# A change to a kernel

A Trainium2 kernel in raw Bass. Each change is traced through the code before it is run; then its result is given, and at the end why.

## The inputs

The reference program's inputs, by name, type and shape:

~~~text
L0_attn_x: float32 [4, 512, 128]
L0_attn_w_qkv: float32 [384, 128]
L0_attn_b_qkv: float32 [384]
L0_attn_w_out: float32 [128, 128]
L0_attn_b_out: float32 [128]
L0_ffn_Wg: float32 [128, 8]
L0_ffn_W1: float32 [8, 128, 256]
L0_ffn_b1: float32 [8, 256]
L0_ffn_W2: float32 [8, 256, 128]
L0_ffn_b2: float32 [8, 128]
L0_c: float32 [4, 128]
L0_wmod: float32 [128, 768]
L1_attn_Wq: float32 [128, 128]
L1_attn_Wk: float32 [128, 128]
L1_attn_Wv: float32 [128, 128]
L1_attn_Wo: float32 [128, 128]
L1_attn_bo: float32 [128]
L1_attn_betas: float32 [1, 4, 1, 1]
L1_attn_mem: float32 [4, 32, 32]
L1_attn_z: float32 [4, 32, 1]
L1_ffn_Wqkv: float32 [6, 128, 3072]
L1_ffn_q_scale: float32 [6, 64]
L1_ffn_k_scale: float32 [6, 64]
L1_ffn_Wo: float32 [6, 1024, 128]
L1_ffn_ln_g: float32 [6, 128]
L1_ffn_ln_b: float32 [6, 128]
L1_ffn_W1: float32 [6, 128, 682]
L1_ffn_b1: float32 [6, 682]
L1_ffn_W2: float32 [6, 341, 128]
L1_ffn_b2: float32 [6, 128]
L1_c: float32 [4, 128]
L1_wmod: float32 [128, 768]
~~~

## The kernel

This version passes the check below. Parts that the changes do not touch are left out, as marked.

~~~python
import math
from contextlib import ExitStack
import numpy as np
import concourse.bass as bass
from concourse import mybir
F32 = mybir.dt.float32
F32R = mybir.dt.float32r
BF16 = mybir.dt.bfloat16
ALU = mybir.AluOpType
ACT = mybir.ActivationFunctionType
AX = mybir.AxisListType
P = 128
B = 4
S = 512
T = S // P
EPS = 1e-5
BIG = -1e30
# ... lines 18 to 20 left out
DEPTH, HL, DL, WIN = 6, 16, 64, 32
INNER = HL * DL
PAIRS = HL // 2
DI = int(P * 4 * 2 / 3)
CH = [(0, P), (P, P), (2 * P, DI - 2 * P)]
FFC = len(CH)
GW = 32
G = P // GW
# ... lines 29 to 31 left out
def shape_constants():
# ... lines 33 to 36 left out
    alibi = np.where(d <= 0, d, BIG).astype(f)
    causal = np.where(d <= 0, 0.0, BIG).astype(f)
# ... lines 39 to 42 left out
    first = ok & ~((p[:, None] < WIN) & (j < WIN))
    wmask = np.stack([np.where(ok, 0.0, BIG), np.where(first, 0.0, BIG)], 1).astype(f)
    half = np.arange(0, DL, 2, dtype=f)
# ... lines 46 to 50 left out
    power = (t - S // 2) / f(WIN // 2)
# ... lines 52 to 63 left out
class Chain:
    def __init__(self, eng, sem, base=0):
        self.eng, self.sem, self.base, self.n = eng, sem, base, 0
# ... lines 67 to 69 left out
    def mark(self, ins):
        ins.then_inc(self.sem, 1)
        self.n += 1
    def settle(self):
        self.eng.wait_ge(self.sem, self.base + self.n)
DVE_A = 64
def build(nc, ins, out):
    ctx = ExitStack()
# ... lines 78 to 89 stand in the diff
        rot = sb("rot", [P, 4, T, DL])
        rev = sb("rev", [P, T, NE])
# ... lines 92 to 100 left out
        cw = sb("cw", [P, 3, 2, B])
        modT = sb("modT", [P, B, NMOD])
        gsgn = sb("gsgn", [P, B, NMOD])
        gneg = sb("gneg", [P, B, NMOD])
# ... lines 105 to 111 stand in the diff
        qks = sb("qks", [P, 2, DEPTH, DL])
        lcol = sb("lcol", [P, DEPTH, 9])
        lcur = sb("lcur", [P, 9])
        rtab = sb("rtab", [P, 4, T, DL])
# ... lines 116 to 128 stand in the diff
        Qm = nc.alloc_sbuf_tensor_at("Qm", [P, 2, S], F32R, offset=slab_at + 8 * G * S)
        ARENA = 27504
        arena = sb("arena", [P, ARENA])
        class Area:
            def __init__(self):
                self.at = 0
# ... lines 135 to 169 left out
        wmod = setup.take(2, 6 * P)
        rt = a.take(12, T * NE)
# ... lines 172 to 178 stand in the diff
        ss = a.take(2, 2 * HL).rearrange("p k (h u) -> p k h u", u=2)
        rr = a.take(2, HL)
        Vt = a.take(T, INNER)
        qT = a.take(PAIRS, P)
        kT = a.take(PAIRS, WIN + S)
# ... lines 184 to 191 left out
        fa = a.take(FFC, S)
        V2 = slab[:, 0:G * INNER].rearrange("p (b w f) -> p b w f", b=2, w=G)
        On = slab[:, G * INNER:(G + 1) * INNER]
        pj = ctx.enter_context(nc.psum_tensor("pj", [P, 2, S], F32))
        tr = ctx.enter_context(nc.psum_tensor("tr", [P, 2, S], F32))
        sc = ctx.enter_context(nc.psum_tensor("sc", [P, 2, S], F32))
        oo = ctx.enter_context(nc.psum_tensor("oo", [P, 2, S], F32))
# ... lines 199 to 204 left out
        ld_q, ld_k, ld_v, ld_wo, ld_ff = sem("ld_q"), sem("ld_k"), sem("ld_v"), sem("ld_wo"), sem("ld_ff")
        st_out = sem("st_out")
        dve_c, pool_c = sem("dve_c"), sem("pool_c")
        zeroed, passed = sem("zeroed"), sem("passed")
# ... lines 209 to 225 left out
        lg_mm, lg_sub, lg_exp, routed, s_tr, s_ev = (
            sem("lg_mm"), sem("lg_sub"), sem("lg_exp"), sem("routed"), sem("s_tr"), sem("s_ev"))
# ... lines 228 to 234 stand in the diff
            sem("qk_tr"), sem("qk_cp"), sem("sc_mm"), sem("t_sub"), sem("e_exp"), sem("ri_ok"))
        e_tr, on_ok, on_tr = sem("e_tr"), sem("on_ok"), sem("on_tr")
        v2_in = (sem("v2_even"), sem("v2_odd"))
        pt_cp, o_mm, o_cp, wo_mm, y_att, xs_f = (
            sem("pt_cp"), sem("o_mm"), sem("o_cp"), sem("wo_mm"), sem("y_att"), sem("xs_f"))
        w1_mm, gelu_ev, ff_ev, w2_mm, y_ff = (
            sem("w1_mm"), sem("gelu_ev"), sem("ff_ev"), sem("w2_mm"), sem("y_ff"))
        lnb_in, lnb_var, lnb_rstd, lnb_norm, lnb_back, lnb_out = (
            sem("lnb_in"), sem("lnb_var"), sem("lnb_rstd"), sem("lnb_norm"), sem("lnb_back"), sem("lnb_out"))
        wmask_ok = sem("wmask_ok")
        lc_ok = sem("lc_ok")
# ... lines 246 to 250 left out
        LNB = (lnb_in, lnb_var, lnb_rstd, lnb_norm, lnb_back, lnb_out, lnb_bn, lnb_ag)
        LNA_BANKS = [(tr[:, 0], tr[:, 1]) if i in (0, 7) else (sc[:, 1], oo[:, 1]) if i in (3, 4)
# ... lines 253 to 258 stand in the diff
                eng.wait_ge(s_, v_)
        def apart(eng):
            eng.sem_inc(passed, 1)
        block = ctx.enter_context(nc.Block())
        N_CONST = []
# ... lines 264 to 288 stand in the diff
                sp.dma_start(dst, src, allow_slow_non_contiguous=True).then_inc((ld_const, ld_late)[late], 16)
                N_CONST.append(late)
            load(ident[:, :], ins["ident"])
# ... lines 292 to 299 left out
            sp.wait_ge(zeroed, 1)
            for j in range(2):
                for c in range(3):
                    load(bst[c * GW:(c + 1) * GW, 0, j, :],
                         ins["L0_attn_b_qkv"][j * P:(j + 1) * P].rearrange("(g r) -> r g", g=G))
            load(bv[:, :], ins["L0_attn_b_qkv"][2 * P:3 * P].partition_broadcast(P))
# ... lines 306 to 312 stand in the diff
                sp.dma_start(xtok, x_v[bass.ds(b, 1)].rearrange("a p t k -> (a p) t k")).then_inc(ld_x, 16)
            load_x(0)
            load(wg[:, :], ins["L0_ffn_Wg"], 1)
            load(mw1, ins["L0_ffn_W1"].rearrange("e k h -> k e h"), 1)
            load(mw2, ins["L0_ffn_W2"].rearrange("e (c k) n -> k e c n", c=2), 1)
            for c in range(2):
                load(mb1[:, :, c], ins["L0_ffn_b1"][:, c * P:(c + 1) * P].rearrange("e k -> k e"), 1)
# ... lines 320 to 326 stand in the diff
                load(memz[h * D1:(h + 1) * D1, P + h:P + h + 1], ins["L1_attn_z"][h], 1)
            load(wmask[:, :, :], ins["wmask"], 1)
            load(rot[:, :, :, :], ins["rot"], 1)
# ... lines 330 to 333 left out
            for k, (o, n) in enumerate(CH):
                for part_ in range(2):
                    load(lcol[0:n, :, 3 + 3 * part_ + k],
                         ins["L1_ffn_b1"][:, part_ * DI + o:part_ * DI + o + n].rearrange("l k -> k l"), 1)
# ... lines 338 to 350 stand in the diff
                sp.dma_start(wo[:, :, :], w_v[bass.ds(l, 1)].rearrange("a k p n -> (a k) p n")
                             ).then_inc(ld_wo, 16)
            def ff_weights(l):
                wait(sp, w2_mm, l * B)
                apart(sp)
                sp.dma_start(w1[:, :], ins["L1_ffn_W1"][bass.ds(l, 1)].rearrange("a k n -> (a k) n")
                             ).then_inc(ld_ff, 16)
                for k, (o, n) in enumerate(CH):
                    sp.dma_start(w2[0:n, k, :],
                                 ins["L1_ffn_W2"][bass.ds(l, 1), o:o + n, :].rearrange("a k n -> (a k) n")
                                 ).then_inc(ld_ff, 16)
            def windows(g, t):
                sp.wait_ge(v_cp, g * 2 + 2)
                apart(sp)
                wait(sp, o_mm, g - 1)
                apart(sp)
                for u in range(2):
                    f = slice(u * S, (u + 1) * S)
                    for w in range(1, G):
                        sp.dma_start(V2[u * DL:(u + 1) * DL, t % 2, w, :],
                                     Vt[(w - 1) * WIN:(w + 1) * WIN, t, f]).then_inc(v2_in[t % 2], 16)
                    sp.dma_start(V2[u * DL + WIN:(u + 1) * DL, t % 2, 0, :], Vt[0:WIN, t, f]
                                 ).then_inc(v2_in[t % 2], 16)
                    if t > 0:
# ... lines 375 to 391 stand in the diff
            run_slots(sp, slot)
            out_v = out.rearrange("b (t p) k -> b p t k", p=P)
            with sp.Fori(0, B) as b:
                sp.wait_ge(f_cp, b + 1)
                sp.dma_start(out_v[bass.ds(b, 1)].rearrange("a p t k -> (a p) t k"), xn[:, :, :]
                             ).then_inc(st_out, 16)
            sp.wait_ge(st_out, 16 * B)
# ... lines 399 to 404 left out
        def _(pe):
            def mm(o, l, r, start=True, stop=True, **k):
                return nc.tensor.matmul(o, l, r, start=start, stop=stop, **k)
            def tp(o, i):
                return nc.tensor.transpose(o, i, ident[0:i.shape[0], 0:i.shape[0]])
            def norm_in(sems, bank, src):
                for t in range(T):
                    last = tp(bank[:, t * P:(t + 1) * P], src[:, t * P:(t + 1) * P])
                last.then_inc(sems[0], 1)
            def norm_back(sems, bank, k):
                pe.wait_ge(sems[3], k + 1)
                for t in range(T):
                    last = tp(bank[:, t * P:(t + 1) * P], xn[:, t, :])
                last.then_inc(sems[4], 1)
# ... lines 419 to 579 left out
            def project(g, t, c):
                if c < 2:
# ... lines 582 to 588 stand in the diff
                    pr = 4 * (j % 2) + u
                    last = tp(tr[:, j % 2, u * P:(u + 1) * P], ra[:, t % 2, j // 2, pr * P:(pr + 1) * P])
# ... lines 591 to 596 left out
            def turn_out(g, j):
                pe.wait_ge(on_ok, g + 1)
# ... lines 599 to 602 left out
            def window_scores(g, t, u):
                pe.wait_ge(qk_cp, g * 4 + 4)
                wait(pe, t_sub, g)
# ... lines 606 to 616 left out
            def values(n, g, t):
# ... lines 618 to 620 left out
                wait(pe, on_ok, g)
# ... lines 622 to 630 left out
            def ff_up(m, k):
                o, w = CH[k]
# ... lines 633 to 651 stand in the diff
                    for j in range(2):
                        if c_:
                            pe.wait_ge(qk_cp, g * 4 - 4 + j + 1)
                        else:
                            pe.wait_ge(o_cp, g * 2 - 6 + j + 1)
                        turn_probs(g - 2, j)
                def turn_q():
                    for j in range(2):
                        if isinstance(g, int) and g == 2:
                            pe.wait_ge(qk_cp, 2 + j + 1)
                        wait(pe, o_cp, g * 2 - 6 + j + 1)
                        turn(g - 1, t - 1, j)
                def turn_k():
                    for j in range(2):
                        if d_:
                            pe.wait_ge(pt_cp, g * 2 - 4 + j + 1)
                        else:
                            pe.wait_ge(qk_cp, g * 4 - 4 + j + 1)
                        turn(g - 1, t - 1, 2 + j)
                def out_():
                    for j in range(2):
                        if c_:
# ... lines 674 to 752 stand in the diff
            with pe.Fori(0, B) as b:
                pe.wait_ge(x_fin, b + 1)
# ... lines 755 to 759 left out
        def _(ve):
            v = nc.vector
            def ln_stats(sems, bank, k):
                ve.wait_ge(sems[0], k + 1)
                for t in range(T):
                    last = v.bn_stats(stats[:, t, :], bank[:, t * P:(t + 1) * P])
                last.then_inc(sems[6], 1)
                ve.wait_ge(sems[6], k + 1)
                apart(ve)
                for t in range(T):
                    last = v.bn_aggr(mv[:, t, :], stats[:, t, :])
                last.then_inc(sems[7], 1)
                ve.wait_ge(sems[7], k + 1)
                v.tensor_scalar(rstd[:, :], mv[:, :, 1], EPS, None, ALU.add).then_inc(sems[1], 1)
            def ln_apply(sems, bank, k):
                ve.wait_ge(sems[2], k + 1)
                for t in range(T):
                    last = v.tensor_scalar(xn[:, t, :], bank[:, t * P:(t + 1) * P], mv[:, t, 0:1],
                                           rstd[:, t:t + 1], ALU.subtract, ALU.mult)
                last.then_inc(sems[3], 1)
# ... lines 780 to 1012 left out
            def clamp(g, k):
                ve.wait_ge(ss_ok, g * 4 + 2 * k + 2)
                wait(ve, qk_rdy, g * 2 - 2 + k + 1)
                apart(ve)
                v.tensor_reduce(rr[:, k, :], ss[:, k, :, :], AX.X, ALU.max).then_inc(r_ok, 1)
            def soft1(g):
# ... lines 1019 to 1022 left out
                v.tensor_tensor(Tm.rearrange("p (a u) b -> p u a b", u=2),
                                sc[:, :, :].rearrange("p u (a b) -> p u a b", b=2 * WIN),
                                mx.rearrange("p (u a) -> p u a", u=2).unsqueeze(3)
                                .broadcast_to([P, 2, PAIRS, 2 * WIN]), ALU.subtract).then_inc(t_sub, 1)
            def soft2(g):
                ve.wait_ge(e_exp, g + 1)
                v.tensor_reduce(sm, Ex, AX.X, ALU.add).then_inc(sm_ok, 1)
                ve.wait_ge(sm_ok, g + 1)
                v.reciprocal(ri, sm).then_inc(ri_ok, 1)
            def weighted(g):
                ve.wait_ge(ri_ok, g + 1)
                wait(ve, on_tr, g * 2)
                ve.wait_ge(o_mm, g + 1)
                apart(ve)
                v.tensor_tensor(On.rearrange("p (a u d) -> p u a d", u=2, d=DL),
# ... lines 1038 to 1043 stand in the diff
                    v.tensor_tensor(rtab[:, 2 * k], rot[:, 2 * k], qv.broadcast_to([P, T, DL]), ALU.mult)
                    for u in range(2):
                        h_ = slice(u * DL // 2, (u + 1) * DL // 2)
                        o_ = slice((1 - u) * DL // 2, (2 - u) * DL // 2)
                        last = v.tensor_tensor(rtab[:, 2 * k + 1, :, h_], rot[:, 2 * k + 1, :, h_],
                                               qks[:, k, bass.ds(l, 1), o_].broadcast_to([P, T, DL // 2]),
                                               ALU.mult)
                last.then_inc(tabs, 1)
                ve.wait_ge(tabs, l + 1)
                apart(ve)
            def ff_gate(m, k):
                w = CH[k][1]
                ve.wait_ge(gelu_ev, m * FFC + k + 1)
# ... lines 1057 to 1115 stand in the diff
                ch = Chain(ve, dve_c, b * 2 + dve_setup + B // 2 * DVE_A)
                wait(ve, f_tr, b)
                ch.do(v.tensor_copy(mcur[:, 0:1, :], modT[:, bass.ds(b, 1), :]))
                ch.do(v.tensor_scalar(tmp[:, :], YT[:, bass.ds(b * S, S)], mcur[:, 0, 6 + GB:7 + GB], None,
                                      ALU.mult))
                v.tensor_tensor(xcur[:, 0, :], XT[:, bass.ds(b * S, S)], tmp[:, :], ALU.add).then_inc(x_fin, 1)
                ve.wait_ge(f_tr, b + 1)
                wait(ve, st_out, b * 16)
# ... lines 1124 to 1128 left out
        def _(ac):
            def act(o, i, f, **k):
                return nc.scalar.activation(o, i, f, **k)
# ... lines 1132 to 1134 left out
            def ln_finish(sems, bank, k, scale, bias, dst):
                ac.wait_ge(sems[4], k + 1)
                act(dst, bank, ACT.Identity, scale=scale, bias=bias).then_inc(sems[5], 1)
            def norm_end(p, i):
                c_, s_ = LN_COLS[i // 2]
# ... lines 1140 to 1148 left out
            def attention(p, k, u_):
# ... lines 1150 to 1193 left out
                act(oTs, tr[:, 0], ACT.Copy).then_inc(of_ev, 1)
# ... lines 1195 to 1208 left out
            with ac.Fori(0, B // 2) as p:
                ac.wait_ge(mod_cur, p + 1)
                norm_end(p, 0)
                for k in range(2):
                    attention(p, k, 0)
                    attention(p, k, 1)
                    if k == 0:
                        ac.wait_ge(ld_late, n_late)
                        experts(p, 0)
# ... lines 1218 to 1229 stand in the diff
            def copy_v(g, t, c):
                ac.wait_ge(pj_mm, g * 6 + c + 5)
                act(Vt[:, t, :].rearrange("p (u a d) -> p a u d", u=2, d=DL)[:, 4 * c:4 * c + 4],
                    pj[:, c].rearrange("p (a u d) -> p a u d", u=2, d=DL), ACT.Copy).then_inc(v_cp, 1)
            def take_qk_part(g, t, j):
# ... lines 1235 to 1238 left out
                act(dst, src, ACT.Copy).then_inc(qk_cp, 1)
            def take_probs(g, j):
                ac.wait_ge(e_tr, g * 2 + j + 1)
                if j == 0:
                    wait(ac, o_mm, g)
                act(PT[:, 4 * j:4 * j + 4, :], tr[:, j].rearrange("p (a b) -> p a b", b=P), ACT.Copy
                    ).then_inc(pt_cp, 1)
            def take_out(g, t, j):
                ac.wait_ge(on_tr, g * 2 + j + 1)
                act(oT[:, 4 * j:4 * j + 4, t * P:(t + 1) * P], tr[:, j].rearrange("p (a b) -> p a b", b=P),
                    ACT.Copy).then_inc(o_cp, 1)
            def gelu(m, k):
                w = CH[k][1]
# ... lines 1252 to 1263 stand in the diff
                    ac.wait_ge(t_sub, g)
                    wait(ac, e_tr, g * 2 - 2)
# ... lines 1266 to 1279 stand in the diff
                    square(g, 1)
# ... lines 1281 to 1328 stand in the diff
            p_ = nc.gpsimd
            ch = Chain(gp, pool_c)
            p_.memset(bst[:, :, :, :], 0.0).then_inc(zeroed, 1)
            p_.memset(memz[:, :], 0.0).then_inc(zeroed, 1)
            p_.memset(lcol[:, :, :], 0.0).then_inc(zeroed, 1)
            ch.do(p_.memset(half_neg[:, :], -0.5))
            gp.wait_ge(ld_const, n_const)
            def power(sems, k):
                gp.wait_ge(sems[1], k + 1)
                p_.tensor_tensor(rstd[:, :], rstd[:, :], half_neg[:, 0:T], ALU.pow).then_inc(sems[2], 1)
            def mask_heads(p, u_):
                b, hb, sbs, gb, ab, li = places(p, 0, u_)
                for h in range(H0):
# ... lines 1342 to 1344 left out
                    gp.wait_ge(st_lo, ab * 2 * G + 2 * g_ + 1)
                    if h >= 2:
                        gp.wait_ge(scores, (hb + h - 1) * T)
# ... lines 1348 to 1350 left out
            with gp.Fori(0, B // 2) as p:
                power(LNA, p * 8)
                mask_heads(p, 0)
                mask_heads(p, 1)
# ... lines 1355 to 1361 stand in the diff
                gp.wait_ge(rot_ev, g * 4 + 2 * k + 2)
                r_ = ra[:, t % 2, k, :]
                p_.tensor_tensor(r_, r_, rb[:, k, :], ALU.add).then_inc(sum_ok, 1)
                gp.wait_ge(r_ok, g * 2 + k + 1)
                p_.tensor_tensor(rr[:, k, :], rr[:, k, :], half_neg[:, 0:HL], ALU.pow).then_inc(pow_ok, 1)
                gp.wait_ge(sum_ok, g * 2 + k + 1)
                gp.wait_ge(pow_ok, g * 2 + k + 1)
# ... lines 1369 to 1382 stand in the diff
        'L1_attn_Wv', 'L1_attn_Wo', 'L1_attn_bo', 'L1_attn_betas', 'L1_attn_mem', 'L1_attn_z',
        'L1_ffn_Wqkv', 'L1_ffn_q_scale', 'L1_ffn_k_scale', 'L1_ffn_Wo', 'L1_ffn_ln_g', 'L1_ffn_ln_b',
# ... lines 1385 to 1398 left out
~~~

## The check

Each version is built for the chip and then run in the instruction-level simulator with its race detector on. The run must end, and the outputs must be finite and agree with the reference within bounds. A version can fail by a data race, a semaphore race, a deadlock, NaN or inf, wrong values, a read of memory that it has not written, or a refusal by the build. The simulator fills memory that was never written with NaN and refuses most reads of bytes that still belong to an earlier tile.

## Change 1, to the kernel above

~~~diff
--- before.py
+++ after.py
@@ -78,12 +78,15 @@
     with ctx:
         def sb(name, shape, dt=F32):
             return ctx.enter_context(nc.sbuf_tensor(name, shape, dt))
+        def here():
+            return (nc.sbuf_base + 31) // 32 * 32
         def sem(name):
             return ctx.enter_context(nc.semaphore(name))
         ident = sb("ident", [P, P])
         identb = sb("identb", [P, P], BF16)
-        alibi = sb("alibi", [P, S])
-        causal = sb("causal", [P, S])
+        biases_at = here()
+        biases = sb("biases", [P, 2, S])
+        alibi, causal = biases[:, 0, :], biases[:, 1, :]
         hm = sb("hm", [P, GW // D0])
         wmask = sb("wmask", [P, 2, 2 * WIN])
         wmaskb = sb("wmaskb", [P, 2, 2 * WIN], BF16)
@@ -105,7 +108,11 @@
         mcur = sb("mcur", [P, 2, NMOD])
         memz = sb("memz", [P, P + H1])
         beta = sb("beta", [P, 3, H1])
-        wqkv = sb("wqkv", [P, 3 * INNER])
+        wqkv_at = here()
+        wqkv = sb("wqkv", [P, 3, INNER])
+        w_lo = nc.alloc_sbuf_tensor_at("w_lo", [P, 3, INNER], F32R, offset=wqkv_at)
+        w_hi = (sb("wq_hi", [P, INNER], F32R), sb("wk_hi", [P, INNER], F32R),
+                nc.alloc_sbuf_tensor_at("wv_hi", [P, INNER], F32R, offset=biases_at))
         wo = sb("wo", [P, PAIRS, P])
         w1 = sb("w1", [P, 2 * DI])
         w2 = sb("w2", [P, FFC, P])
@@ -116,13 +123,17 @@
         XT = sb("XT", [P, B * S])
         YT = sb("YT", [P, B * S])
         xcur = sb("xcur", [P, 2, S])
+        hT_at = here()
         hT = sb("hT", [P, 2, S])
+        xs_lo = nc.alloc_sbuf_tensor_at("xs_lo", [P, S], F32R, offset=hT_at + 4 * S)
         xn = sb("xn", [P, T, P])
         stats = sb("stats", [P, T, 6])
         mv = sb("mv", [P, T, 2])
         rstd = sb("rstd", [P, T])
+        tmp_at = here()
         tmp = sb("tmp", [P, S])
-        slab_at = nc.sbuf_base
+        xs_hi = nc.alloc_sbuf_tensor_at("xs_hi", [P, S], F32R, offset=tmp_at)
+        slab_at = here()
         slab = sb("slab", [P, (2 * G + 2) * S])
         Qst = nc.alloc_sbuf_tensor_at("Qst", [P, G, S], F32R, offset=slab_at)
         Kst = nc.alloc_sbuf_tensor_at("Kst", [P, G, S], F32R, offset=slab_at + 4 * G * S)
@@ -172,7 +183,7 @@
         rs4 = a.take(6, T)
         sT = a.take(S)
         a = Area()
-        xsA, xsF, hB = tmp, xcur[:, 0, :], hT[:, 0, :]
+        xsF, hB = xcur[:, 0, :], hT[:, 0, :]
         ra = a.take(2, 2 * INNER).rearrange("p r (k n) -> p r k n", k=2)
         rb = a.take(2, INNER)
         sq = a.take(2, S)
@@ -228,7 +239,8 @@
         m_h, m_relu, m_bc, m_sc, m_y = (
             sem("m_h"), sem("m_relu"), sem("m_bc"), sem("m_sc"), sem("m_y"))
         y_in = sem("y_in")
-        xs_a, tabs = sem("xs_a"), sem("tabs")
+        xs_h, xs_m, xs_l, tabs = sem("xs_h"), sem("xs_m"), sem("xs_l"), sem("tabs")
+        wh_ok, wl_ok = (sem("wq_h"), sem("wk_h"), sem("wv_h")), (sem("wq_l"), sem("wk_l"), sem("wv_l"))
         pj_mm, sq_ev, rot_ev, ss_ok, qk_rdy, v_cp = (
             sem("pj_mm"), sem("sq_ev"), sem("rot_ev"), sem("ss_ok"), sem("qk_rdy"), sem("v_cp"))
         qk_tr, qk_cp, sc_mm, t_sub, e_exp, ri_ok = (
@@ -253,6 +265,7 @@
                      else (oo[:, 0], oo[:, 1]) for i in range(8)]
         LN_COLS = ((CA, SA), (CB, SB), (6 + CA, 6 + SA), (6 + CB, 6 + SB))
         FFB = (sc, tr, oo)
+        LD_W = (ld_q, ld_k, ld_v)
         LNB_BANKS = (oo[:, 0], oo[:, 1])
         def wait(eng, s_, v_):
             if not (isinstance(v_, int) and v_ <= 0):
@@ -264,25 +277,34 @@
         NB = DEPTH * B
         NTILE = NB * T
         class Slot:
-            def __init__(self, n, t, l, b, m, lm=None, ym=None, new=True, c_=True, d_=True):
-                self.args = (n, t, new, c_, d_, m, lm)
-                self.l, self.b, self.ym = l, b, ym
-                self.starts = new and t == 0 and isinstance(b, int)
-                self.later = new and isinstance(b, int) and not isinstance(l, int)
+            def __init__(self, l, b, t):
+                self.l, self.b, self.t = l, b, t
+                self.n = l * B + b
+                self.g = self.n * T + t
+                first, last = isinstance(l, int) and l == 0, isinstance(l, int) and l == DEPTH
+                self.later = not isinstance(l, int)
+                self.new = not last
+                self.c_ = t < 1 and b == 0 if last else not (first and b == 0 and t < 1)
+                self.d_ = t < 2 and b == 0 if last else not (first and b == 0 and t < 2)
+                self.m1 = None if (first and b < 1) or (last and b > 0) else self.n - 1
+                self.m2 = None if first and b < 2 else self.n - 2
+                self.l1 = l if b >= 1 else l - 1
+                self.l2 = l if b >= 2 else l - 1
+                self.y0, self.y1, self.y2 = ((b - k) % B * S for k in range(3))
+                self.ahead = None if last or (b == B - 1 and isinstance(l, int) and l == DEPTH - 1) else (b + 1) % B * S
         def run_slots(eng, slot):
+            tiles = [(b, t) for b in range(B) for t in range(T)]
+            for b, t in tiles[:-1]:
+                slot(Slot(0, b, t))
+            with eng.Fori(1, DEPTH) as l:
+                slot(Slot(l - 1, *tiles[-1]))
+                for b, t in tiles[:-1]:
+                    slot(Slot(l, b, t))
+            slot(Slot(DEPTH - 1, *tiles[-1]))
             for t in range(T):
-                slot(Slot(0, t, 0, 0, m=None, c_=t >= 1, d_=t >= 2))
-            with eng.Fori(1, B) as b:
-                for t in range(T):
-                    slot(Slot(b, t, 0, b, m=b - 1, lm=0, ym=b - 1))
-            with eng.Fori(1, DEPTH) as l:
-                for t in range(T):
-                    slot(Slot(l * B, t, l, 0, m=l * B - 1, lm=l - 1, ym=B - 1))
-                with eng.Fori(1, B) as b:
-                    for t in range(T):
-                        slot(Slot(l * B + b, t, l, b, m=l * B + b - 1, lm=l, ym=b - 1))
-            for t in range(T):
-                slot(Slot(NB, t, DEPTH, 0, m=NB - 1, lm=DEPTH - 1, ym=B - 1, new=False, c_=t < 1, d_=t < 2))
+                slot(Slot(DEPTH, 0, t))
+            for t in range(2):
+                slot(Slot(DEPTH, 1, t))
         @block.sync
         def _(sp):
             def load(dst, src, late=0):
@@ -306,7 +328,7 @@
             load(bout[:, 0:1], ins["L0_attn_b_out"].unsqueeze(1))
             load(bout[:, 1:2], ins["L1_attn_bo"].unsqueeze(1))
             load(hm[:, :], ins["hm"])
-            load(alibi[:, :], ins["alibi"])
+            load(alibi, ins["alibi"])
             x_v = ins["L0_attn_x"].rearrange("b (t p) k -> b p t k", p=P)
             def load_x(b):
                 sp.wait_ge(x_tr, b + 1)
@@ -320,7 +342,7 @@
             load(mb2[:, :], ins["L0_ffn_b2"], 1)
             load(rev[:, :, :], ins["rev"], 1)
             load_x(1)
-            load(causal[:, :], ins["causal"], 1)
+            load(causal, ins["causal"], 1)
             sp.wait_ge(zeroed, 3)
             for h in range(H1):
                 load(memz[h * D1:(h + 1) * D1, h * D1:(h + 1) * D1], ins["L1_attn_mem"][h], 1)
@@ -338,13 +360,12 @@
             with sp.Fori(2, B) as b:
                 load_x(b)
             w_v = ins["L1_ffn_Wo"].rearrange("l (p k) n -> l k p n", k=P)
-            def qkv_weights(l):
-                for k, s_ in enumerate((ld_q, ld_k, ld_v)):
-                    wait(sp, pj_mm, l * (6 * T * B) - 4 + 2 * k if not (isinstance(l, int) and l == 0) else 0)
-                    apart(sp)
-                    sp.dma_start(wqkv[:, k * INNER:(k + 1) * INNER],
-                                 ins["L1_ffn_Wqkv"][bass.ds(l, 1), :, k * INNER:(k + 1) * INNER]
-                                 .rearrange("a k n -> (a k) n")).then_inc(s_, 16)
+            def qkv_weights(l, k):
+                wait(sp, pj_mm, (l * (T * B) - 1) * 6 + 2 + 2 * k)
+                apart(sp)
+                sp.dma_start(wqkv[:, k, :],
+                             ins["L1_ffn_Wqkv"][bass.ds(l, 1), :, k * INNER:(k + 1) * INNER]
+                             .rearrange("a k n -> (a k) n")).then_inc(LD_W[k], 16)
             def wo_weights(l):
                 wait(sp, wo_mm, l * (2 * B))
                 apart(sp)
@@ -375,17 +396,21 @@
                         sp.dma_start(V2[u * DL:u * DL + WIN, t % 2, 0, :], Vt[P - WIN:P, t - 1, f]
                                      ).then_inc(v2_in[t % 2], 16)
             def slot(s_):
-                n, t, new, c_, d_, m, lm = s_.args
-                g = n * T + t
-                if s_.later and t == 0:
-                    qkv_weights(s_.l)
-                if c_:
+                l, b, t, g = s_.l, s_.b, s_.t, s_.g
+                if s_.later and b == 0 and t == 0:
+                    qkv_weights(l, 2)
+                if s_.c_:
                     windows(g - 1, (t - 1) % T)
-                if s_.later and t == 2:
-                    wo_weights(s_.l)
-                if s_.later and t == 3:
-                    ff_weights(s_.l)
-            qkv_weights(0)
+                if s_.later and b == 0 and t == 2:
+                    wo_weights(l)
+                if s_.later and b == 1 and t == 1:
+                    ff_weights(l)
+                if s_.ahead is not None and b == B - 1 and t == T - 1:
+                    qkv_weights(l + 1, 0)
+                    qkv_weights(l + 1, 1)
+            for k in range(3):
+                sp.dma_start(wqkv[:, k, :], ins["L1_ffn_Wqkv"][0, :, k * INNER:(k + 1) * INNER]
+                             ).then_inc(LD_W[k], 16)
             wo_weights(0)
             ff_weights(0)
             sp.wait_ge(zeroed, 7)
@@ -582,7 +607,11 @@
                     wait(pe, v_cp, g * 2 - 1 + c)
                 else:
                     pe.wait_ge(rot_ev, g * 4 + c - 1)
-                mm(pj[:, c % 2], xsA[:, t * P:(t + 1) * P], wqkv[:, c * S:(c + 1) * S]).then_inc(pj_mm, 1)
+                x_, w_ = slice(t * P, (t + 1) * P), slice(c % 2 * S, (c % 2 + 1) * S)
+                k = c // 2
+                mm(pj[:, c % 2], xs_hi[:, x_], w_hi[k][:, w_], stop=False)
+                mm(pj[:, c % 2], xs_hi[:, x_], w_lo[:, k, w_], start=False, stop=False)
+                mm(pj[:, c % 2], xs_lo[:, x_], w_hi[k][:, w_], start=False).then_inc(pj_mm, 1)
             def turn(g, t, j):
                 pe.wait_ge(qk_rdy, g * 2 + j // 2 + 1)
                 for u in range(4):
@@ -633,19 +662,19 @@
                 mm(FFB[k][0:w, 0], w1[:, DI + o:DI + o + w], hB)
                 mm(FFB[k][0:w, 1], w1[:, o:o + w], hB).then_inc(w1_mm, 1)
             def slot(s_):
-                n, t, new, c_, d_, m, lm = s_.args
-                g = n * T + t
+                l, b, t, n, g = s_.l, s_.b, s_.t, s_.n, s_.g
+                new, c_, d_, m1, m2 = s_.new, s_.c_, s_.d_, s_.m1, s_.m2
                 n2, t2 = (n, t - 2) if t >= 2 else (n - 1, t + 2)
-                ff = m is not None
+                tiles = g - 2 if new or b == 0 and t < 3 else NTILE
                 def values_():
-                    if ff and t == 0:
-                        pe.wait_ge(y_ff, m + 1)
-                    if ff and t == 1:
-                        pe.wait_ge(y_att, m * 2 + 1)
-                    if ff and t == 2:
-                        pe.wait_ge(y_att, m * 2 + 2)
-                    if ff and t == 3:
-                        pe.wait_ge(lnb_out, m + 1)
+                    if t == 0 and m1 is not None:
+                        pe.wait_ge(y_att, m1 * 2 + 1)
+                    if t == 1 and m2 is not None:
+                        pe.wait_ge(y_ff, m2 + 2)
+                    if t == 2 and m1 is not None:
+                        pe.wait_ge(y_att, m1 * 2 + 2)
+                    if t == 3 and m1 is not None:
+                        pe.wait_ge(lnb_out, m1 + 1)
                     values(n2, g - 2, t2)
                 def turn_probs_():
                     pe.wait_ge(e_exp, g - 1)
@@ -674,79 +703,83 @@
                             pe.wait_ge(qk_cp, g * 4 - 4 + 2 + j + 1)
                         else:
                             pe.wait_ge(pt_cp, g * 2 - 4 + j + 1)
-                        if ff and t == 3:
-                            pe.wait_ge(ff_ev, m * FFC + 2)
+                        if t == 0 and m2 is not None:
+                            pe.wait_ge(ff_ev, m2 * FFC + 2)
                         turn_out(g - 2, j)
-                def wo_half(i):
+                def wo_half(m, i):
                     pe.wait_ge(o_cp, (m * T + 2 + 2 * i) * 2)
-                    pe.wait_ge(on_ok, g - 2)
-                    if i == 0:
-                        pe.wait_ge(ld_wo, lm * 16 + 16)
                     half = slice(i * (S // 2), (i + 1) * (S // 2))
                     for p_ in range(PAIRS):
                         last = mm(oo[:, 0, half], wo[:, p_, :], oT[:, p_, half], start=(p_ == 0),
                                   stop=(p_ == PAIRS - 1))
                     last.then_inc(wo_mm, 1)
                 if new:
-                    if s_.starts:
-                        pe.wait_ge(ld_q, s_.l * 16 + 16)
+                    if b == 0 and t == 0:
+                        pe.wait_ge(wl_ok[0], l + 1)
                     if t < 2:
-                        pe.wait_ge(xs_a, n * 2 + t + 1)
+                        pe.wait_ge(xs_l, n * 2 + t + 1)
                     project(g, t, 0)
                     project(g, t, 1)
                 if c_:
                     turn_q()
-                if ff and 1 <= t <= 2:
-                    wo_half(t - 1)
-                if ff and t == 3:
-                    norm_back(LNB, LNB_BANKS[1], m)
+                if t == 0 and m2 is not None:
+                    pe.wait_ge(t_sub, g - 1 if c_ else NTILE)
+                    pe.wait_ge(lnb_out, m2 + 1)
+                    if b == 2:
+                        pe.wait_ge(ld_ff, s_.l2 * 64 + 64)
+                    ff_up(m2, 0)
+                if t == 1 and m2 is not None:
+                    for k, (o, w) in enumerate(CH):
+                        pe.wait_ge(ff_ev, m2 * FFC + 3)
+                        last = mm(oo[:, 0], w2[0:w, k, :], fa[0:w, k, :], start=(k == 0), stop=(k == FFC - 1))
+                    last.then_inc(w2_mm, 1)
+                if t == 2 and m1 is not None:
+                    pe.wait_ge(on_ok, g - 2)
+                    wo_half(m1, 1)
                 if new:
-                    if s_.starts:
-                        pe.wait_ge(ld_k, s_.l * 16 + 16)
+                    if b == 0 and t == 0:
+                        pe.wait_ge(wl_ok[1], l + 1)
                     project(g, t, 2)
                 if d_:
                     turn_probs_()
-                if ff and t == 3:
-                    pe.wait_ge(lnb_out, m + 1)
-                    pe.wait_ge(t_sub, g - 1 if new else NTILE)
-                    pe.wait_ge(ld_ff, lm * 64 + 64)
-                    ff_up(m, 0)
+                if t == 3 and m1 is not None:
+                    norm_back(LNB, LNB_BANKS[1], m1)
                 if c_:
                     turn_k()
+                if new:
+                    project(g, t, 3)
                 if d_:
                     values_()
-                if new:
-                    project(g, t, 3)
+                if t == 0 and m2 is not None:
+                    if c_:
+                        pe.wait_ge(qk_cp, g * 4)
+                    ff_up(m2, 1)
                 if c_:
-                    if ff and t == 3:
-                        pe.wait_ge(ff_ev, m * FFC + 1)
+                    if t == 0 and m2 is not None:
+                        pe.wait_ge(ff_ev, m2 * FFC + 1)
                     window_scores(g - 1, (t - 1) % T, 0)
                 if new:
-                    if s_.starts:
-                        pe.wait_ge(ld_v, s_.l * 16 + 16)
+                    if b == 0 and t == 0:
+                        pe.wait_ge(wl_ok[2], l + 1)
                     project(g, t, 4)
-                if ff and t == 3:
-                    pe.wait_ge(qk_cp, g * 4 if new else NTILE * 4)
-                    pe.wait_ge(o_cp, g * 2 - 4 if new else NTILE * 2)
-                    ff_up(m, 1)
                 if c_:
                     window_scores(g - 1, (t - 1) % T, 1)
+                if t == 0 and m2 is not None:
+                    pe.wait_ge(on_ok, g - 1 if d_ else NTILE)
+                    ff_up(m2, 2)
+                if d_:
+                    out_()
+                if t == 2 and m1 is not None:
+                    pe.wait_ge(xs_f, m1 + 1)
+                    pe.wait_ge(on_ok, g - 1 if d_ else NTILE)
+                    norm_in(LNB, LNB_BANKS[0], xsF)
                 if new:
                     project(g, t, 5)
-                if ff and t == 3:
-                    pe.wait_ge(on_ok, g - 1 if d_ else NTILE)
-                    ff_up(m, 2)
-                if d_:
-                    out_()
-                if ff and t == 2:
-                    pe.wait_ge(xs_f, m + 1)
-                    pe.wait_ge(on_ok, g - 1 if d_ else NTILE)
-                    norm_in(LNB, LNB_BANKS[0], xsF)
-                if ff and t == 3:
-                    for k, (o, w) in enumerate(CH):
-                        pe.wait_ge(ff_ev, m * FFC + 3)
-                        last = mm(oo[:, 0], w2[0:w, k, :], fa[0:w, k, :], start=(k == 0), stop=(k == FFC - 1))
-                    last.then_inc(w2_mm, 1)
+                if new and t == 3:
+                    if b == 0:
+                        pe.wait_ge(ld_wo, l * 16 + 16)
+                    pe.wait_ge(on_ok, g - 1)
+                    wo_half(n, 0)
             pe.wait_ge(wmask_ok, 1)
             run_slots(pe, slot)
             pe.wait_ge(y_ff, NB + 1)
@@ -1038,6 +1071,9 @@
                                 oo[:, :, :].rearrange("p u (a d) -> p u a d", d=DL),
                                 ri.rearrange("p (a u) -> p u a", u=2).unsqueeze(3)
                                 .broadcast_to([P, 2, PAIRS, DL]), ALU.mult).then_inc(on_ok, 1)
+            def weights_low(l, k):
+                ve.wait_ge(wh_ok[k], l + 1)
+                v.tensor_tensor(w_lo[:, k, :], wqkv[:, k, :], w_hi[k][:, :], ALU.subtract).then_inc(wl_ok[k], 1)
             def tables(l):
                 for k in range(2):
                     qv = qks[:, k, bass.ds(l, 1), :]
@@ -1057,59 +1093,64 @@
                 v.scalar_tensor_tensor(out=fa[0:w, k, :], in0=FFB[k][0:w, 1], scalar=lcur[0:w, 3 + k:4 + k],
                                        in1=ge[0:w, k, :], op0=ALU.add, op1=ALU.mult).then_inc(ff_ev, 1)
             def slot(s_):
-                n, t, new, c_, d_, m, lm = s_.args
-                g = n * T + t
-                ff = m is not None
-                y = YT[:, bass.ds(s_.ym * S, S)] if ff else None
+                l, b, t, n, g = s_.l, s_.b, s_.t, s_.n, s_.g
+                new, c_, d_, m1, m2 = s_.new, s_.c_, s_.d_, s_.m1, s_.m2
                 def add_attention(i):
-                    half = YT[:, bass.ds(s_.ym * S + i * (S // 2), S // 2)]
-                    ve.wait_ge(wo_mm, m * 2 + i + 1)
+                    half = YT[:, s_.y1 + i * (S // 2):s_.y1 + (i + 1) * (S // 2)]
+                    ve.wait_ge(wo_mm, m1 * 2 + i + 1)
                     apart(ve)
                     v.tensor_tensor(half, oo[:, 0, i * (S // 2):(i + 1) * (S // 2)], half, ALU.add
                                     ).then_inc(y_att, 1)
-                if s_.starts:
-                    tables(s_.l)
-                if ff and t == 3:
-                    ln_apply(LNB, LNB_BANKS[0], m)
+                if new and b == 0 and t == 0:
+                    tables(l)
                 if new:
                     wait(ve, qk_tr, g * 4 - 8 + 2)
                     rotate(g, t, 0)
                     lengths(g, 0)
-                if d_:
-                    soft2(g - 2)
+                if t == 3 and m1 is not None:
+                    ln_apply(LNB, LNB_BANKS[0], m1)
                 if new:
                     rotate(g, t, 1)
                     lengths(g, 1)
                     clamp(g, 0)
-                if ff and 1 <= t <= 2:
-                    add_attention(t - 1)
-                if ff and t == 3:
-                    ve.wait_ge(lc_ok, m + 1)
-                    ff_gate(m, 0)
+                if t == 0 and m1 is not None:
+                    add_attention(0)
+                if t == 1 and m2 is not None:
+                    y = YT[:, s_.y2:s_.y2 + S]
+                    ve.wait_ge(w2_mm, m2 + 1)
+                    apart(ve)
+                    v.scalar_tensor_tensor(out=y, in0=oo[:, 0], scalar=lcur[:, 2:3], in1=y,
+                                           op0=ALU.add, op1=ALU.add).then_inc(y_ff, 1)
+                if t == 2 and m1 is not None:
+                    add_attention(1)
+                if d_:
+                    soft2(g - 2)
+                if t == 0 and m2 is not None:
+                    ff_gate(m2, 0)
                 if new:
                     wait(ve, qk_tr, g * 4 - 8 + 4)
                     rotate(g, t, 2)
                     lengths(g, 2)
+                if d_:
+                    weighted(g - 2)
+                if new:
                     rotate(g, t, 3)
                     lengths(g, 3)
                     clamp(g, 1)
-                if d_:
-                    weighted(g - 2)
-                if ff and t == 3:
-                    ff_gate(m, 1)
+                if t == 0 and m2 is not None:
+                    ff_gate(m2, 1)
                 if c_:
                     soft1(g - 1)
-                if ff and t == 2:
-                    ln_stats(LNB, LNB_BANKS[0], m)
-                if ff and t == 3:
-                    ff_gate(m, 2)
-                    ve.wait_ge(w2_mm, m + 1)
-                    apart(ve)
-                    v.scalar_tensor_tensor(out=y, in0=oo[:, 0], scalar=lcur[:, 2:3], in1=y,
-                                           op0=ALU.add, op1=ALU.add).then_inc(y_ff, 1)
+                if t == 0 and m2 is not None:
+                    ff_gate(m2, 2)
+                if t == 2 and m1 is not None:
+                    ln_stats(LNB, LNB_BANKS[0], m1)
+                if s_.ahead is not None and b == B - 1 and t == T - 1:
+                    weights_low(l + 1, 1)
             v.tensor_copy(wmaskb[:, :, :], wmask[:, :, :]).then_inc(wmask_ok, 1)
             ve.sem_inc(y_ff, 1)
-            ve.wait_ge(zeroed, 8)
+            ve.wait_ge(zeroed, 9)
+            weights_low(0, 1)
             run_slots(ve, slot)
             ve.wait_ge(y_ff, NB + 1)
             def finish(b):
@@ -1218,12 +1259,16 @@
                         experts(p, 1)
                 norm_end(p, 7)
             hp = P // 2
-            ac.wait_ge(zeroed, 8)
+            ac.wait_ge(zeroed, 9)
             ac.wait_ge(y_in, B + 1)
             def shifted(dst, y, lo, hi):
                 act(dst[0:hp, lo:hi], y[0:hp, lo:hi], ACT.Copy)
                 a_ = max(lo, 1)
                 return act(dst[hp:P, a_:hi], y[hp:P, a_ - 1:hi - 1], ACT.Copy)
+            def weights_high(l, k):
+                ac.wait_ge(LD_W[k], l * 16 + 16)
+                apart(ac)
+                act(w_hi[k][:, :], wqkv[:, k, :], ACT.Copy).then_inc(wh_ok[k], 1)
             def square(g, c):
                 ac.wait_ge(pj_mm, g * 6 + c + 1)
                 act(sq[:, c % 2], pj[:, c % 2], ACT.Square).then_inc(sq_ev, 1)
@@ -1252,12 +1297,14 @@
                 ac.wait_ge(w1_mm, m * FFC + k + 1)
                 act(ge[0:w, k, :], FFB[k][0:w, 0], ACT.Gelu, bias=lcur[0:w, 6 + k:7 + k]).then_inc(gelu_ev, 1)
             def slot(s_):
-                n, t, new, c_, d_, m, lm = s_.args
-                g, g2, t2 = n * T + t, n * T + t - 2, (t - 2) % T
-                ff = m is not None
+                l, b, t, n, g = s_.l, s_.b, s_.t, s_.n, s_.g
+                new, c_, d_, m1, m2 = s_.new, s_.c_, s_.d_, s_.m1, s_.m2
+                g2, t2 = g - 2, (t - 2) % T
                 def out_():
                     if t == 2:
-                        wait(ac, wo_mm, n * 2)
+                        wait(ac, wo_mm, n * 2 - 1)
+                    if t == 0:
+                        wait(ac, wo_mm, n * 2 - 2)
                     for j in range(2):
                         take_out(g2, t2, j)
                 def exp_():
@@ -1266,14 +1313,7 @@
                     wait(ac, sm_ok, g - 1)
                     apart(ac)
                     act(Ex, Tm, ACT.Exp, scale=8.0).then_inc(e_exp, 1)
-                y0 = YT[:, bass.ds(s_.b * S, S)] if new and t == 0 else None
                 if new:
-                    if t == 0:
-                        if not (isinstance(s_.l, int) and s_.l == 0):
-                            ac.wait_ge(y_ff, n - B + 2)
-                        wait(ac, pj_mm, n * (6 * T) - 18)
-                        apart(ac)
-                        shifted(xsA, y0, 0, P).then_inc(xs_a, 1)
                     wait(ac, ss_ok, g * 4 - 1)
                     square(g, 0)
                     wait(ac, ss_ok, g * 4)
@@ -1281,48 +1321,62 @@
                 if c_:
                     take_qk_part(g - 1, (t - 1) % T, 0)
                     take_qk_part(g - 1, (t - 1) % T, 1)
-                if ff and t == 3:
-                    ac.wait_ge(lc_ok, m + 1)
-                    ln_finish(LNB, LNB_BANKS[1], m, lcur[:, 0:1], lcur[:, 1:2], hB)
+                if new and t == 0:
+                    wait(ac, pj_mm, n * (6 * T))
+                    apart(ac)
+                    shifted(xs_hi, YT[:, s_.y0:s_.y0 + S], P, S).then_inc(xs_h, 1)
+                if t == 0 and m2 is not None:
+                    gelu(m2, 0)
                 if new:
-                    if t == 0:
-                        wait(ac, pj_mm, n * (6 * T))
-                        apart(ac)
-                        shifted(xsA, y0, P, S).then_inc(xs_a, 1)
                     ac.wait_ge(ss_ok, g * 4 + 1)
                     square(g, 2)
                 if d_:
                     take_probs(g2, 0)
                     take_probs(g2, 1)
-                if ff and t == 3:
-                    gelu(m, 0)
+                if t == 3 and m1 is not None:
+                    ac.wait_ge(lc_ok, m1 + 1)
+                    ln_finish(LNB, LNB_BANKS[1], m1, lcur[:, 0:1], lcur[:, 1:2], hB)
                 if c_:
                     take_qk_part(g - 1, (t - 1) % T, 2)
                     take_qk_part(g - 1, (t - 1) % T, 3)
                 if new:
                     ac.wait_ge(ss_ok, g * 4 + 2)
                     square(g, 3)
-                if ff and t == 2:
-                    y = YT[:, bass.ds(s_.ym * S, S)]
-                    ac.wait_ge(y_att, m * 2 + 2)
+                if t == 0 and m2 is not None:
+                    gelu(m2, 1)
+                if t == 2 and m1 is not None:
+                    ac.wait_ge(y_att, m1 * 2 + 2)
                     apart(ac)
-                    shifted(xsF, y, 0, S).then_inc(xs_f, 1)
-                    ac.wait_ge(y_ff, m + 1)
+                    shifted(xsF, YT[:, s_.y1:s_.y1 + S], 0, S).then_inc(xs_f, 1)
+                    wait(ac, y_ff, n)
                     apart(ac)
-                    act(lcur[:, :].unsqueeze(1), lcol[:, bass.ds(lm, 1), :], ACT.Copy).then_inc(lc_ok, 1)
+                    act(lcur[:, :].unsqueeze(1), lcol[:, bass.ds(s_.l1, 1), :], ACT.Copy).then_inc(lc_ok, 1)
+                if s_.ahead is not None and t == 3:
+                    if b == B - 1:
+                        weights_high(l + 1, 0)
+                    if not (isinstance(l, int) and l == 0 and b < B - 1):
+                        ac.wait_ge(y_ff, n + 1 - B + 2)
+                    ac.wait_ge(pj_mm, n * (6 * T) + 6)
+                    apart(ac)
+                    shifted(xs_hi, YT[:, s_.ahead:s_.ahead + S], 0, P).then_inc(xs_h, 1)
                 if new:
                     wait(ac, o_mm, g - T + 2)
+                    if b == 0 and t == 0:
+                        weights_high(l, 2)
                     copy_v(g, t, 0)
-                if ff and t == 3:
-                    gelu(m, 1)
+                if t == 0 and m2 is not None:
+                    gelu(m2, 2)
+                if s_.ahead is not None and b == B - 1 and t == 3:
+                    weights_high(l + 1, 1)
+                if d_:
+                    out_()
                 if new:
                     copy_v(g, t, 1)
-                if ff and t == 3:
-                    gelu(m, 2)
-                if d_:
-                    out_()
                 if c_:
                     exp_()
+            weights_high(0, 0)
+            shifted(xs_hi, YT[:, 0:S], 0, P).then_inc(xs_h, 1)
+            weights_high(0, 1)
             run_slots(ac, slot)
         @block.gpsimd
         def _(gp):
@@ -1355,7 +1409,7 @@
                 for i in range(3, 8):
                     power(LNA, p * 8 + i)
             gp.wait_ge(y_in, B + 1)
-            for area in (kT[:, :, 0:WIN], V2, xsA[:, 0:1], xsF[:, 0:1]):
+            for area in (kT[:, :, 0:WIN], V2, xs_hi[:, 0:1].bitcast(F32), xs_lo[:, 0:1].bitcast(F32), xsF[:, 0:1]):
                 p_.memset(area, 0.0).then_inc(zeroed, 1)
             p_.memset(ss[:, :, :, 1], 1e-24).then_inc(zeroed, 1)
             def normed(g, t, k):
@@ -1369,14 +1423,42 @@
                 r3 = r_.rearrange("p (h d) -> p h d", d=DL)
                 p_.tensor_tensor(r3, r3, rr[:, k, :].unsqueeze(2).broadcast_to([P, HL, DL]), ALU.mult
                                  ).then_inc(qk_rdy, 1)
+            def low_half(k, y, lo, hi):
+                gp.wait_ge(xs_h, k)
+                apart(gp)
+                hp = P // 2
+                p_.tensor_tensor(xs_lo[0:hp, lo:hi], y[0:hp, lo:hi], xs_hi[0:hp, lo:hi], ALU.subtract
+                                 ).then_inc(xs_m, 1)
+                gp.wait_ge(xs_m, k)
+                a_ = max(lo, 1)
+                p_.tensor_tensor(xs_lo[hp:P, a_:hi], y[hp:P, a_ - 1:hi - 1], xs_hi[hp:P, a_:hi], ALU.subtract
+                                 ).then_inc(xs_l, 1)
+                gp.wait_ge(xs_l, k)
+                apart(gp)
+            def weights_low(l, k):
+                gp.wait_ge(wh_ok[k], l + 1)
+                p_.tensor_tensor(w_lo[:, k, :], wqkv[:, k, :], w_hi[k][:, :], ALU.subtract).then_inc(wl_ok[k], 1)
             def slot(s_):
-                n, t, new, c_, d_, m, lm = s_.args
-                g = n * T + t
-                if m is not None and t == 3:
-                    power(LNB, m)
-                if new:
+                l, b, t, n, g = s_.l, s_.b, s_.t, s_.n, s_.g
+                if t == 3 and s_.m1 is not None:
+                    power(LNB, s_.m1)
+                if s_.new:
+                    if t == 0:
+                        wait(gp, qk_rdy, g * 2)
+                        low_half(n * 2 + 2, YT[:, s_.y0:s_.y0 + S], P, S)
                     normed(g, t, 0)
+                    if b == 0 and t == 0:
+                        weights_low(l, 2)
+                    if s_.ahead is not None and t == 3:
+                        gp.wait_ge(qk_rdy, g * 2 + 1)
+                        if b == B - 1:
+                            weights_low(l + 1, 0)
+                            gp.wait_ge(wl_ok[0], l + 2)
+                        low_half(n * 2 + 3, YT[:, s_.ahead:s_.ahead + S], 0, P)
                     normed(g, t, 1)
+            weights_low(0, 0)
+            gp.wait_ge(wl_ok[0], 1)
+            low_half(1, YT[:, 0:S], 0, P)
             run_slots(gp, slot)
 _INS = ['L0_attn_x', 'L0_attn_w_qkv', 'L0_attn_b_qkv', 'L0_attn_w_out', 'L0_attn_b_out', 'L0_ffn_Wg',
         'L0_ffn_W1', 'L0_ffn_b1', 'L0_ffn_W2', 'L0_ffn_b2', 'L0_c', 'L0_wmod', 'L1_attn_Wq', 'L1_attn_Wk',
~~~

### Trace

1. Hunks in order.
 - Allocation: `here()`. `biases` holds `alibi`/`causal`; `wv_hi` overlays it. `w_lo` overlays `wqkv`, `xs_hi` overlays `tmp`, `xs_lo` overlays `hT[:,1]`. New buffers `wq_hi`, `wk_hi`.
 - Semaphores: `xs_a` becomes `xs_h`, `xs_m`, `xs_l`; `wh_ok[3]` and `wl_ok[3]` are new.
 - `Slot`/`run_slots`: one loop over layers, rotated by one tile; attention-out lags by m1, the feed-forward by m2.
 - SP: q and k weights prefetched in tile (b=3, t=3), v in (0,0); wo at (0,2), ff at (1,1).
 - PE: `project` becomes three matmuls into `pj`; `wo_half`, `ff_up` and w2 move between slots on `oo`, `sc`, `tr`.
 - DVE: reordered slot, `weights_low(.,1)`, `zeroed` 9.
 - ACT: `weights_high`, early `shifted(xs_hi)`, gelu at t=0.
 - Pool: memsets, `low_half`, `weights_low(.,0)` and `(.,2)`.

2. Sizes. `biases` is 2*512*4 = 4096 bytes and `wv_hi` 1024*4 = 4096. `hT_at + 4*S` is byte 2048, which is `hT[:,1]`; `hB` is `hT[:,0]`, so they are disjoint. `xs_hi` fills the 2048 bytes of `tmp`. Real growth is 8192 bytes for `wq_hi`, `wk_hi`. The total cannot be formed because allocation lines are left out.

3. Are the overlaid bytes free? `alibi`, `causal`, `tmp` and `hT` serve the first phase. ACT writes only after `ac.wait_ge(y_in, B + 1)` and Pool after its own `y_in` wait. The line that increments `y_in` is left out, so this rests on that gate, which already guarded `tmp` as `xsA`. At the end `finish` writes `tmp` after `y_ff >= NB + 1`, downstream of every projection.

4. `zeroed`: 3 early memsets, five areas, then `ss`: 3+5+1 = 9, matching both new waits. SP keeps 7; V2 is the fifth, so its dependency is covered. Column 0 of `xs_hi` and `xs_lo` on the upper half is never written by `shifted` or `low_half` (`a_ = max(lo, 1)`); the two memsets supply it.

5. Counts on the split input. `xs_h`: 1 before the loop, n*2+2 at t=0, n*2+3 at t=3. Pool uses the same k: 1, 2, 3, 4 for n=0,1. PE waits `n * 2 + t + 1` on `xs_l`: 1 then 2 at n=0; 3 at n=1, supplied in n=0's t=3. The last tile (l=5, b=3, t=3) has `ahead = None`, and no later projection reads it.

6. Could ACT overwrite columns PE still reads? At t=3 it writes 0:P after `pj_mm >= n*24+6`, all six projections of tile 0. At t=0 it writes P:S after n*24, everything of n-1. Pool's earlier reads precede PE's through `xs_l`. Closed for both halves.

7. Is YT current? For n=3 the wait is `y_ff >= 3+1-4+2 = 2`: one from `sem_inc`, one from m=0, which lands in slot n=2, t=1. For n=7 it is 6, m=4, landing at n=6. Pool reads y behind `xs_h`, hence behind this wait.

8. Weights overwritten in place. DMA l+1 for k waits `((l+1)*16-1)*6+2+2k`; at l=0, 92, 94, 96. The last tile's g is 15, and its projections 0-1, 2-3, 4-5 reach 92, 94, 96. Then `LD_W` frees ACT to write `w_hi`, `wh_ok` frees the subtraction, and `wl_ok` frees PE at l+1. Each subtraction writes exactly the bytes of its first operand.

9. Does the prefetch deadlock in tile (l,3,3)? ACT's `weights_high(l+1,0)` follows `square(g,3)`, needing projection 3 only; SP needs projection 1. Pool has done `normed(g,0)` and waits for ACT. Projection 3 needs `rot_ev`, `norm_back` and `turn_k`, whose Pool inputs come from `power(LNB)` at the slot's head and from slot g-1. `weights_high(l+1,1)` needs projection 3; DVE's `weights_low` is last in its slot. No cycle.

10. Tile (l,0,0): SP loads v after the previous projection 5. PE waits `wl_ok[2]` at projection 4; Pool supplies it after `normed(g,0)`, ACT before `copy_v`. ACT's gelu 1, queued ahead, needs `ff_up(m2,1)`, issued before projection 4, which needs `qk_cp >= 4g`, copied before `square(g,3)`. No cycle.

11. PSUM `sc`, `tr`: `ff_up(m2,0)` waits `t_sub >= g-1`, and scores then wait `ff_ev` +1. `ff_up(m2,1)` waits `qk_cp >= 4g`, and `turn_out` waits `ff_ev` +2. At (6,1,0) `c_` is false and the `qk_cp` wait is skipped; `wo_half(23,1)` already waited `o_cp >= 192`, every copy out of `tr`.

12. PSUM `oo`: `wo_half(n,0)` at t=3 waits `on_ok >= g-1`; values at t=0 wait `y_att`. `ff_up(m2,2)` waits `on_ok >= g-1`. The w2 matmuls at t=1 wait only `ff_ev` +3. Is tile g-3 still being read there? In slot t=0 `weighted` precedes `ff_gate(m2,2)` on DVE, and PE already waited `on_ok`. Values at t=1 wait `y_ff >= m2+2`. At t=2, `wo_half` waits `on_ok >= g-2`, values wait the second `y_att`, and norm-in waits `on_ok >= g-1`; t=3 values wait `lnb_out`. Bank by bank, every user has a wait.

13. Removed `lc_ok` wait on DVE. `ff_gate` reads `lcur`. ACT waited `lc_ok >= m1+1` before `ln_finish` at t=3, and the later gelu's `gelu_ev` carries that. The rewrite at t=2 waits `y_ff >= n`, which is m2's sum. The `l1` index gives l-1 at b=0, as m1 requires.

14. `oT`: `take_out` at t=2 waits `wo_mm >= 2n-1`, the first half of n-1; at t=0 it waits 2n-2, the second half of n-2. wo loads at (0,2) after `l*8`, reached by that slot's `wo_half`; ff loads at (1,1) after w2 count `l*4`, m = 4l-1, same slot. `ld_ff` 64 per layer is four DMAs.

15. Slot order: `weighted(g-2)` now sits before rotate 3. Projection 5 needs rotate 3; values are issued before projection 5, and projection 4 needs only rotate 2. Final tiles: (6,1,1) does w2 for m2=23, giving `y_ff` 25 = NB+1.

16. Operands: the three matmuls use F32R on both sides, one start and one stop, one 512-column bank. Pool subtractions touch SBUF only, with matching partition ranges. The Trainium skill says consecutive Pool instructions do not order their cores; `low_half` waits `xs_m` and `xs_l` regardless.

17. The forecast is a pass. The riskiest access is the in-place refill of `wqkv`/`w_lo` and the `w_hi` buffers while PE finishes a layer; `wait(sp, pj_mm, (l * (T * B) - 1) * 6 + 2 + 2 * k)` closes it. Remaining doubt is space and the unseen readers of the first phase.

Verdict before the run: it passes the check (chance of passing: 77 in 100).

### Result

The version passed the check. It also gave the right result on a Trainium2 chip.

## Why change 1 passed

A near version read memory that it had not written, or went out of bounds:

~~~text
RuntimeError: Attempt to read data for sbuf tensor xs_hi_52 (id: 52) accessed memory that's potentially conflicting with
  - tmp (line 80, 
~~~

From that version to this one:

~~~diff
--- before.py
+++ after.py
@@ -671,5 +671,5 @@
                         pe.wait_ge(y_att, m1 * 2 + 1)
                     if t == 1 and m2 is not None:
-                        pe.wait_ge(y_ff, m2 + 1)
+                        pe.wait_ge(y_ff, m2 + 2)
                     if t == 2 and m1 is not None:
                         pe.wait_ge(y_att, m1 * 2 + 2)
@@ -725,4 +725,5 @@
                 if t == 0 and m2 is not None:
                     pe.wait_ge(t_sub, g - 1 if c_ else NTILE)
+                    pe.wait_ge(lnb_out, m2 + 1)
                     if b == 2:
                         pe.wait_ge(ld_ff, s_.l2 * 64 + 64)
@@ -1409,5 +1410,5 @@
                     power(LNA, p * 8 + i)
             gp.wait_ge(y_in, B + 1)
-            for area in (kT[:, :, 0:WIN], V2, tmp[:, 0:1], hT[:, 1, 0:1], xsF[:, 0:1]):
+            for area in (kT[:, :, 0:WIN], V2, xs_hi[:, 0:1].bitcast(F32), xs_lo[:, 0:1].bitcast(F32), xsF[:, 0:1]):
                 p_.memset(area, 0.0).then_inc(zeroed, 1)
             p_.memset(ss[:, :, :, 1], 1e-24).then_inc(zeroed, 1)
~~~

The easiest place to break was column 0 of `xs_hi` in the upper 64 partitions. `shifted` starts there at `a_ = max(lo, 1)`, so only a memset supplies that column, while PE reads it in the first projection of every sequence. `xs_hi` is a second name for the bytes of `tmp`.

The line that keeps it right is the Pool memset loop with `xs_hi[:, 0:1].bitcast(F32), xs_lo[:, 0:1].bitcast(F32)`. The near version cleared the same bytes as `tmp[:, 0:1], hT[:, 1, 0:1]`. Its message says a read of `xs_hi` met memory conflicting with `tmp`. The reader is not named; likely it is PE's projection, since that column never received a write under `xs_hi`.

The deciding rule is the check's: most reads are refused while their bytes belong to another tile. The message shows it at work. In the kernel before the change `xsA` was `tmp` itself, so a write and a read shared one name.

The order also holds: ACT waits `zeroed` 9 (3 + 5 + 1) before its first `xs_h`, Pool's `low_half` waits on that, and PE waits `xs_l`. On a chip the near version's zeros would land in the same bytes (not run).

The trace in hindsight. The deciding step is 4: `max(lo, 1)` leaves column 0 of the upper half to the memsets, and 3 + 5 + 1 = 9 orders them. It did not ask under which name those bytes are written, which is what the near version got wrong; step 17 placed the greatest risk in the weight refill instead. The recounts agree: 92, 94, 96 in step 8; 2 and 6 in step 7; 192 in step 11; 25 in step 15. Steps 2 and 3 rested on left-out lines, the space total and the increments of `y_in`; the pass settles the space, and in the simulator the first-phase readers. The chip run gave right values.

To carry over. When a new tensor is laid over another's bytes, list the bytes that its regular writers skip, here a pad column, and check that the write that fills them uses the name under which they are read.
